# A change to a kernel

A Trainium2 kernel in raw Bass. Each change is traced through the code before it is run; then its result is given, and at the end why.

## The inputs

From the reference program:

~~~python
kernel_name = 'mk_gnn_ffn_d2_gnn_r32_20dd61'
~~~

The reference program's inputs, by name, type and shape:

~~~text
x: float32 [3125, 256]
src: int32 [53125]
dst: int32 [53125]
edge_attr_4: float32 [53125, 4]
edge_attr_8: float32 [53125, 8]
node_vec1: float32 [3125, 1]
L0_gnn_eps: float32 [1]
L0_gnn_W1: float32 [256, 512]
L0_gnn_b1: float32 [512]
L0_gnn_W2: float32 [512, 256]
L0_gnn_b2: float32 [256]
L0_gnn_gamma: float32 [256]
L0_gnn_beta: float32 [256]
L0_ffn_gate_w: float32 [256, 16]
L0_ffn_gate_b: float32 [16]
L0_ffn_w1: float32 [16, 256, 512]
L0_ffn_b1: float32 [16, 512]
L0_ffn_w2: float32 [16, 512, 256]
L0_ffn_b2: float32 [16, 256]
L0_ffn_gamma: float32 [256]
L0_ffn_beta: float32 [256]
L1_gnn_sc_w0: float32 [64, 64]
L1_gnn_sc_w1: float32 [64, 64]
L1_gnn_lin1_w0: float32 [64, 64]
L1_gnn_lin1_w1: float32 [64, 64]
L1_gnn_fc_w1: float32 [8, 64]
L1_gnn_fc_w2: float32 [64, 256]
L1_gnn_lin2_w00: float32 [64, 64]
L1_gnn_lin2_w01: float32 [64, 64]
L1_gnn_lin2_w10: float32 [64, 64]
L1_gnn_lin2_w11: float32 [64, 64]
L1_ffn_W1: float32 [256, 1024]
L1_ffn_b1: float32 [1024]
L1_ffn_Wg: float32 [1024, 8]
L1_ffn_bg: float32 [8]
L1_ffn_Wd: float32 [8, 1024, 256]
L1_ffn_bd: float32 [8, 256]
~~~

## The kernel

This version passes the check below. Parts that the changes do not touch are left out, as marked.

~~~python
from contextlib import ExitStack
import math
import concourse.bass as bass
from concourse import mybir
N, D = 3125, 256
E = 53125
P = 125
T = N // P
G = 5
NG = T // G
W = G * P
CUTS = [(0, 313), (313, W)]
# ... lines 13 to 15 left out
REC = 16
# ... lines 17 to 19 left out
SLOTS = 8
NEB = -(-NEB // SLOTS) * SLOTS
TOK = 128
# ... lines 23 to 26 left out
MUL = 64
INV_MUL = 1.0 / math.sqrt(MUL)
SILU_NORM = 1.679
# ... lines 30 to 37 left out
class Phase:
# ... lines 39 to 51 left out
    def sb(self, name, shape, dt=F32):
        return self.ctx.enter_context(self.nc.sbuf_tensor(f"{self.name}_{name}", shape, dt))
    def ps(self, name, shape, dt=F32):
        return self.ctx.enter_context(self.nc.psum_tensor(f"{self.name}_ps_{name}", shape, dt))
    def sem(self, name):
        self.taken.append(self.nc.alloc_semaphore(f"{self.name}_{name}"))
        return self.taken[-1]
    def sems(self, name, n):
        return [self.sem(f"{name}{j}") for j in range(n)]
def load_inputs(nc, k):
    with Phase(nc, "load") as ph:
# ... lines 63 to 65 left out
        loaded, zeroed, made = ph.sem("loaded"), ph.sem("zeroed"), ph.sem("made")
# ... lines 67 to 123 left out
def pass_on(eng, gate):
    eng.sem_inc(gate, 1)
# ... lines 126 to 131 left out
        self.out_done, self.gate = ph.sem("ln_out_done"), ph.sem("ln_gate")
# ... lines 133 to 172 left out
        def sb(name, shape, dt=F32):
            return held.enter_context(nc.sbuf_tensor(f"edges_{name}", shape, dt))
        e = Kept()
        e.rec = sb("rec", [128, EC, REC])
        e.onehot = sb("onehot", [128, ER, T, EG], BF16)
# ... lines 178 to 271 left out
def place_edges(nc, k, e):
    BG = T * EG
    with Phase(nc, "place") as ph:
# ... lines 275 to 287 left out
        rank_ready, rank_read, staged = ph.sem("rank_ready"), ph.sem("rank_read"), ph.sem("staged")
        scattered = ph.sems("scattered", G)
        tail_made, stored, tail_stored, gate = ph.sem("tail_made"), ph.sem("stored"), ph.sem("tail_stored"), ph.sem("gate")
# ... lines 291 to 385 left out
def row(buf, at, lo=0, hi=None, parts=P):
    return buf[0:parts, ds(at, 1), lo:hi].rearrange("p o d -> p (o d)")
def sum_neighbours(nc, k):
    with Phase(nc, "sum") as ph:
        rec = [ph.sb(f"rec{s}", [128, 2, REC]) for s in range(SLOTS)]
        got = [[ph.sb(f"got{s}{u}", [128, D]) for u in range(2)] for s in range(SLOTS)]
        onehot = [ph.sb(f"onehot{s}", [128, 2, P]) for s in range(SLOTS)]
        ps_sum = [ph.ps(f"sum{s}", [128, D]) for s in range(SLOTS)]
        rec_in, got_in = ph.sems("rec_in", SLOTS), ph.sems("got_in", SLOTS)
        summed, added = ph.sem("summed"), ph.sem("added")
        masked, gate = ph.sem("masked"), ph.sem("gate")
        block = ph.ctx.enter_context(nc.Block())
        @block.sync
        def _(sp):
            sp.sem_inc(summed, SLOTS)
            with sp.Fori(0, NEB // SLOTS) as i:
                for s in range(SLOTS):
                    n = i * SLOTS + s
                    start = sp.value_load(k.block_start[0:1, ds(n, 1)], min_val=0, max_val=E)
                    sp.wait_ge(summed, n + 1)
# ... lines 406 to 409 left out
        def _(pool):
            with pool.Fori(0, NEB // SLOTS) as i:
                for s in range(SLOTS):
                    pool.wait_ge(rec_in[s], i * 16 + 16)
                    pass_on(pool, gate)
                    for u in range(2):
                        pool.indirect_dma_start(
                            got[s][u][:, :], None, k.xn_dram,
                            bass.IndirectOffsetOnAxis(ap=rec[s][:, u, SRC:SRC + 1].bitcast(U32), axis=0)).then_inc(got_in[s], 16)
        @block.tensor
        def _(pe):
            with pe.Fori(0, NEB // SLOTS) as i:
                for s in range(SLOTS):
                    n = i * SLOTS + s
                    pe.wait_ge(added, n + 1)
                    pe.wait_ge(masked, n * 2 + 2)
# ... lines 426 to 428 left out
                    last.then_inc(summed, 1)
        @block.vector
        def _(dve):
            dve.memset(k.agg[:, :, 0:D], 0.0).then_inc(added, SLOTS)
            def add_sum(n, s):
                tile = dve.value_load(k.block_tile[0:1, ds(n, 1)], min_val=0, max_val=T - 1)
                dve.wait_ge(summed, n + 1 + SLOTS)
                dve.wait_ge(added, n + SLOTS)
                dve.tensor_tensor(row(k.agg, tile, 0, D), ps_sum[s][0:P, :], row(k.agg, tile, 0, D), ALU.add)\
                   .then_inc(added, 1)
            def turn(i, first=False):
                for s in range(SLOTS):
                    n = i * SLOTS + s
                    dve.wait_ge(rec_in[s], i * 16 + 16)
                    for u in range(2):
                        dve.tensor_scalar(onehot[s][:, u, :], k.iota[:, 0:P], k.block_node[:, ds(n, 1)],
                                          rec[s][:, u, DST:DST + 1], ALU.add, ALU.is_equal).then_inc(masked, 1)
# ... lines 446 to 451 left out
def gin_mlp(nc, k):
    HID = 512
    HC = HID // 128
    with Phase(nc, "gin") as ph:
# ... lines 456 to 458 left out
        hid = ph.sb("hid", [128, HC, W])
# ... lines 460 to 462 left out
        scale, shift = ph.sb("scale", [128, 2]), ph.sb("shift", [128, 2])
# ... lines 464 to 466 left out
        w_in = ph.sem("w_in")
        h_made, turned, kept = ph.sem("h_made"), ph.sem("turned"), ph.sem("kept")
        hid_sum, hid_made, out_sum, out_made = ph.sem("hid_sum"), ph.sem("hid_made"), ph.sem("out_sum"), ph.sem("out_made")
        step, bn_std = ph.sem("step"), ph.sem("bn_std")
        bn_made, bn_turned, x_made, gate = ph.sem("bn_made"), ph.sem("bn_turned"), ph.sem("x_made"), ph.sem("gate")
        block = ph.ctx.enter_context(nc.Block())
        @block.sync
        def _(sp):
            sp.dma_start(w1[:, :, :], k.L0_gnn_W1.rearrange("(c p) h -> p c h", p=128)).then_inc(w_in, 16)
            sp.dma_start(w2[:, :, :], k.L0_gnn_W2.rearrange("(c p) h -> p c h", p=128)).then_inc(w_in, 16)
        @block.vector
        def _(dve):
            dve.sem_inc(turned, G)
            with dve.Fori(0, NG) as i:
                for j in range(G):
                    dve.wait_ge(turned, i * G + j + 1)
                    pass_on(dve, gate)
                    dve.scalar_tensor_tensor(h[0:P, j, :], row(k.xn_sb, i * G + j), k.eps[0:P, 0:1], row(k.agg, i * G + j, 0, D),
                                             ALU.mult, ALU.add).then_inc(h_made, 1)
# ... lines 486 to 504 left out
            with dve.Fori(0, NG) as i:
                for m in range(2):
                    dve.wait_ge(bn_turned, i * G + 1)
                    pass_on(dve, gate)
                    dve.tensor_scalar(bn[:, m, :], h2[:, m, ds(i, 1), :].rearrange("p o w -> p (o w)"), scale[:, m:m + 1],
                                      shift[:, m:m + 1], ALU.mult, ALU.add).then_inc(bn_made, 1)
                for j in range(G):
                    dve.wait_ge(bn_turned, i * G + j + 2)
                    pass_on(dve, gate)
                    dve.tensor_tensor(row(k.x_sb, i * G + j), ps_t[j % 2][0:P, :, :].rearrange("p m w -> p (m w)"),
                                      row(k.x_sb, i * G + j), ALU.add).then_inc(x_made, 1)
        @block.scalar
        def _(act):
            with act.Fori(0, NG) as i:
                for j in range(G):
                    act.wait_ge(turned, i * G + j + 1 + G)
                    act.wait_ge(hid_sum, i * 2 * HC + 1)
                    pass_on(act, gate)
                    act.activation(h_t[:, :, j * P:(j + 1) * P], ps_t[j % 2][:, :, 0:P], ACT.Copy).then_inc(kept, 1)
                for c, (a, b) in enumerate(CUTS):
                    for m in range(HC):
                        act.wait_ge(hid_sum, i * 2 * HC + c * HC + m + 2)
                        act.wait_ge(out_sum, i * 4 + 1)
                        pass_on(act, gate)
                        act.activation(hid[:, m, a:b], ps_h[(c * HC + m) % 4][:, 0:b - a], ACT.Relu,
                                       bias=k.cols[:, GNN_B1 + m:GNN_B1 + m + 1]).then_inc(hid_made, 1)
# ... lines 531 to 539 left out
        def _(pe):
            pe.wait_ge(w_in, 32)
            pe.sem_inc(hid_sum, 1)
            pe.sem_inc(out_sum, 1)
            pe.sem_inc(bn_turned, 1)
            pe.sem_inc(kept, 2)
            pe.sem_inc(x_made, 2)
            with pe.Fori(0, NG) as i:
                for j in range(G):
                    pe.wait_ge(h_made, i * G + j + 1)
                    pe.wait_ge(kept, i * G + j + 1)
                    for m in range(2):
                        last = pe.transpose(ps_t[j % 2][:, m, 0:P], h[0:P, j, m * 128:(m + 1) * 128], k.ident[0:P, 0:P])
                    last.then_inc(turned, 1)
                pe.wait_ge(kept, i * G + G + 2)
                for c, (a, b) in enumerate(CUTS):
                    for m in range(HC):
                        n = c * HC + m
                        if c:
                            pe.wait_ge(hid_made, i * 2 * HC + n - 3)
# ... lines 560 to 562 left out
                        last.then_inc(hid_sum, 1)
                for c, (a, b) in enumerate(CUTS):
                    for m in range(2):
                        pe.wait_ge(hid_made, i * 2 * HC + 2 * HC)
                        for q in range(HC):
                            last = pe.matmul(ps_h[2 * c + m][:, 0:b - a], w2[:, q, m * 128:(m + 1) * 128], hid[:, q, a:b],
                                             start=(q == 0), stop=(q == HC - 1))
                        last.then_inc(out_sum, 1)
                pe.wait_ge(out_made, i * 4 + 4)
            with pe.Fori(0, NG) as i:
                pe.wait_ge(bn_made, i * 2 + 2)
                for j in range(G):
                    pe.wait_ge(x_made, i * G + j + 1)
                    for m in range(2):
                        last = pe.transpose(ps_t[j % 2][0:P, m, :], bn[:, m, j * P:(j + 1) * P], k.ident[:, :])
                    last.then_inc(bn_turned, 1)
class Experts:
    def __init__(self, nc, ctx, name, n, picks, hid, own_w1):
# ... lines 581 to 587 stand in the diff
        self.prob = sb("prob", [128, self.cols])
        self.slot_i = sb("slot_i", [128, self.cols], I32)
        self.block_expert = sb("block_expert", [128, self.blocks], I32)
        self.rows = nc.dram_tensor(f"{name}_rows", [self.blocks * TOK, D], F32, kind="Internal").ap()
        self.results = nc.dram_tensor(f"{name}_results", [self.blocks * TOK, D], F32, kind="Internal").ap()
def pick_slots(nc, k, m):
    n, cols = m.n, m.cols
    width = n * cols
    cuts = [(a, min(a + 400, width)) for a in range(0, width, 400)]
    chunks = [(c, min(128, width - c)) for c in range(0, width, 128)]
    with Phase(nc, f"{m.name}_slots") as ph:
        totals = ph.sb("totals", [128, len(chunks)])
        totals_b = ph.sb("totals_b", [128, len(chunks), 128])
        base, rank = ph.sb("base", [128, n, cols]), ph.sb("rank", [128, n, cols])
        start_e, count_e = ph.sb("start_e", [128, n + 1]), ph.sb("count_e", [128, n])
        blk_n, blk_end = ph.sb("blk_n", [128, n]), ph.sb("blk_end", [128, 2, n])
        pad = ph.sb("pad", [128, n])
        cmp, blk_f = ph.sb("cmp", [128, m.blocks, n]), ph.sb("blk_f", [128, m.blocks])
        slot_f = ph.sb("slot_f", [128, cols])
        zeros = ph.sb("zeros", [128, 4, D])
        ps_tot = ph.ps("tot", [128, len(chunks)])
        ps_base = [ph.ps(f"base{c}", [128, 400]) for c in range(len(cuts))]
        ps_rank = [ph.ps(f"rank{c}", [128, 400]) for c in range(len(cuts))]
# ... lines 611 to 613 left out
        flat = m.onehot[:, :, :].rearrange("p e c -> p (e c)")
# ... lines 615 to 618 left out
        def _(sp):
            sp.wait_ge(zero_made, 1)
            for at in range(0, m.blocks, 4):
                c = min(4, m.blocks - at)
                sp.dma_start(m.rows[at * TOK:(at + c) * TOK, :].rearrange("(p c) d -> p c d", c=c),
                             zeros[:, 0:c, :]).then_inc(zero_stored, 16)
            sp.wait_ge(zero_stored, 16 * -(-m.blocks // 4))
        @block.tensor
        def _(pe):
            for c, (at, w) in enumerate(chunks):
                last = pe.matmul(ps_tot[0:w, c:c + 1], flat[0:P, at:at + w], k.ones[0:P, 0:1], start=True, stop=True)
            last.then_inc(tot_ready, 1)
            for c, (a, b) in enumerate(cuts):
# ... lines 632 to 640 left out
        def _(dve):
# ... lines 642 to 647 left out
            for c, (at, w) in enumerate(chunks):
                chain(dve.tensor_copy(totals[0:w, c:c + 1], ps_tot[0:w, c:c + 1]))
                dve.tensor_copy(totals_b[0:w, c, :], totals[0:w, c:c + 1].to_broadcast([w, 128])).then_inc(totb_ready, 1)
# ... lines 651 to 681 left out
def send_rows(nc, k, m):
    with Phase(nc, f"{m.name}_send") as ph:
        row_st, idx_st = ph.sb("row_st", [128, G, D]), ph.sb("idx_st", [128, G, m.picks], I32)
        staged, gate = ph.sem("staged"), ph.sem("gate")
# ... lines 686 to 688 left out
        def _(dve):
            def stage(i, first=False):
                for j in range(G):
# ... lines 692 to 694 left out
                    dve.tensor_copy(row_st[0:P, j, :], row(k.xn_sb, i * G + j)).then_inc(staged, 1)
                    dve.tensor_copy(idx_st[0:P, j, :], m.slot_i[0:P, ds((i * G + j) * m.picks, m.picks)]).then_inc(staged, 1)
# ... lines 697 to 700 left out
        def _(pool):
            with pool.Fori(0, NG) as i:
                for j in range(G):
                    pool.wait_ge(staged, i * 2 * G + 2 * j + 2)
# ... lines 705 to 710 left out
def run_experts(nc, k, m, w1_dram, w2_dram, bias_row, function):
    HC = m.hid // 128
    S = 4
    with Phase(nc, f"{m.name}_run") as ph:
# ... lines 715 to 719 left out
        hid = [ph.sb(f"hid{b}", [128, HC, TOK]) for b in range(2)]
# ... lines 721 to 726 left out
        turned, kept, hid_sum, hid_made, res_sum, res_made = (
            ph.sem(x) for x in ("turned", "kept", "hid_sum", "hid_made", "res_sum", "res_made"))
        gate = ph.sem("gate")
# ... lines 730 to 752 left out
        def _(pe):
# ... lines 754 to 757 left out
            def hidden(n, i, s, b, banks_used=True):
                pe.wait_ge(kept, n + 1)
# ... lines 760 to 845 left out
def route_first(nc, k, m):
    with Phase(nc, "route0") as ph:
# ... lines 848 to 855 left out
        w_in, turned, kept, logit_sum = ph.sem("w_in"), ph.sem("turned"), ph.sem("kept"), ph.sem("logit_sum")
        spread, step, diff_made, ratio_made = ph.sem("spread"), ph.sem("step"), ph.sem("diff_made"), ph.sem("ratio_made")
        gate = ph.sem("gate")
        block = ph.ctx.enter_context(nc.Block())
        STEPS = 2 + 2 * G + 5
# ... lines 861 to 864 left out
        def _(dve):
            with dve.Fori(0, NG) as i:
                at = [i * STEPS]
# ... lines 868 to 919 left out
def combine(nc, k, m, bias_dram, norm):
    K = m.picks
    with Phase(nc, f"{m.name}_combine") as ph:
# ... lines 923 to 925 left out
        got = ph.sb("got", [128, G, K, D])
# ... lines 927 to 935 left out
        bias_sum, z_made, zn_made, stored, gate = (ph.sem(x) for x in ("bias_sum", "z_made", "zn_made", "stored", "gate"))
# ... lines 937 to 956 left out
        def _(dve):
            with dve.Fori(0, NG) as i:
                for j in range(G):
                    dve.tensor_copy(idx_st[0:P, j, :], m.slot_i[0:P, ds((i * G + j) * K, K)]).then_inc(idx_made, 1)
                for j in range(G):
                    cols = ds((i * G + j) * K, K)
                    dve.tensor_tensor(mix[0:P, j, :, :], m.onehot[0:P, :, cols],
                                      m.prob[0:P, cols].unsqueeze(1).to_broadcast([P, m.n, K]), ALU.mult).then_inc(mix_made, 1)
# ... lines 965 to 996 left out
        def _(act):
            with act.Fori(0, NG) as i:
                for j in range(G):
                    act.wait_ge(mix_turned, i * G + j + 1)
                    pass_on(act, gate)
                    act.activation(mix_t[:, j, :], ps_m[j % 2][0:m.n, 0:P], ACT.Copy).then_inc(mix_kept, 1)
# ... lines 1003 to 1005 left out
        def _(pe):
            pe.wait_ge(bias_in, 16)
            pe.sem_inc(mix_kept, 2)
            def tiles(i, first=False):
                for j in range(G):
                    pe.wait_ge(mixed, i * G + j + 1)
                    pe.wait_ge(mix_kept, i * G + j + 1)
                    pe.transpose(ps_m[j % 2][0:m.n, 0:P], mix_w[0:P, j, :], k.ident[0:P, 0:P]).then_inc(mix_turned, 1)
# ... lines 1014 to 1023 left out
def edge_table(nc, k):
    with Phase(nc, "table") as ph:
        ln = LayerNorm(ph)
        raw = ph.sb("raw", [128, 2, 2, 128])
# ... lines 1028 to 1033 left out
        raw_zero, raw_in, w_made = ph.sem("raw_zero"), ph.sem("raw_in"), ph.sem("w_made")
        apart, turned, kept, made, y_made, added = (ph.sem(x) for x in ("apart", "turned", "kept", "made", "y_made", "added"))
        stored, gate = ph.sem("stored"), ph.sem("gate")
        block = ph.ctx.enter_context(nc.Block())
        @block.gpsimd
        def _(pool):
            pool.memset(raw[:, :, :, :], 0.0).then_inc(raw_zero, 1)
        @block.sync
        def _(sp):
            sp.wait_ge(raw_zero, 1)
            for which, (w0, w1) in enumerate([(k.L1_gnn_lin1_w0, k.L1_gnn_lin1_w1), (k.L1_gnn_sc_w0, k.L1_gnn_sc_w1)]):
                sp.dma_start(raw[0:MUL, which, 0, 0:MUL], w0).then_inc(raw_in, 16)
                sp.dma_start(raw[MUL:128, which, 0, MUL:128], w1).then_inc(raw_in, 16)
                sp.dma_start(raw[0:MUL, which, 1, 0:MUL], w1).then_inc(raw_in, 16)
                sp.dma_start(raw[MUL:128, which, 1, MUL:128], w1).then_inc(raw_in, 16)
# ... lines 1049 to 1055 left out
        def _(dve):
            dve.wait_ge(raw_in, 128)
            dve.tensor_scalar(w[:, 0, :, :], raw[:, 0, :, :], INV_MUL, None, ALU.mult).then_inc(w_made, 1)
            dve.tensor_scalar(w[:, 1, :, :], raw[:, 1, :, :], INV_MUL * C_S, None, ALU.mult).then_inc(w_made, 1)
            with dve.Fori(0, NG) as i:
                ln_vector(dve, ln, i, lambda j: row(k.x_sb, i * G + j), lambda j: xs[0:P, j, :])
                for j in range(G):
                    dve.wait_ge(made, i * G + j + 1)
                    pass_on(dve, gate)
                    x, a = row(k.x_sb, i * G + j), k.node_a[0:P, ds(i * G + j, 1)]
                    dve.scalar_tensor_tensor(x[:, 0:MUL], ps_s[j % 2][0:P, 0:MUL], a, x[:, 0:MUL], ALU.mult, ALU.add).then_inc(added, 1)
                    dve.scalar_tensor_tensor(vectors_apart(x), ps_s[j % 2][0:P, MUL:D].rearrange("p (c u) -> p c u", c=3), a,
                                             vectors_apart(x), ALU.mult, ALU.add).then_inc(added, 1)
        @block.scalar
        def _(act):
            def tiles(i, first=False):
                ln_scalar(act, k, ln, i)
                for j in range(G):
                    act.wait_ge(ln.out_done, i * G + j + 1)
                    act.activation(xq[0:P, j, 0:MUL], xs[0:P, j, 0:MUL], ACT.Copy).then_inc(apart, 1)
                    act.activation(xq[0:P, j, MUL:D].rearrange("p (c u) -> p c u", c=3), vectors_apart(xs[0:P, j, :]), ACT.Copy)\
                       .then_inc(apart, 1)
                for j in range(G):
                    act.wait_ge(turned, i * G + j + 1)
                    act.activation(x_t[:, j, :, :], ps_t[j % 2][:, :, 0:P], ACT.Copy).then_inc(kept, 1)
                for j in range(G):
                    act.wait_ge(made, i * G + j + 1)
                    if not first:
                        act.wait_ge(stored, i * 16)
                    pass_on(act, gate)
                    act.activation(y[0:P, j, :], ps_y[j % 2][0:P, :], ACT.Copy, scale=k.node_a[0:P, ds(i * G + j, 1)])\
# ... lines 1087 to 1091 left out
        def _(pe):
            pe.wait_ge(w_made, 2)
            pe.sem_inc(kept, 2)
            def tiles(i, first=False):
                for j in range(G):
                    pe.wait_ge(apart, (i * G + j) * 2 + 2)
                    pe.wait_ge(kept, i * G + j + 1)
                    for q in range(2):
                        last = pe.transpose(ps_t[j % 2][:, q, 0:P], xq[0:P, j, q * 128:(q + 1) * 128], k.ident[0:P, 0:P])
                    last.then_inc(turned, 1)
                for j in range(G):
                    pe.wait_ge(kept, i * G + j + 3)
                    if not first or j >= 2:
                        pe.wait_ge(y_made, i * G + j - 1)
                        pe.wait_ge(added, (i * G + j - 1) * 2)
                    for which, ps in enumerate((ps_y, ps_s)):
                        for q in range(2):
                            last = pe.matmul(ps[j % 2][0:P, q * 128:(q + 1) * 128], x_t[:, j, q, :], w[:, which, q, :],
                                             start=True, stop=True)
                    last.then_inc(made, 1)
            tiles(0, first=True)
            with pe.Fori(1, NG) as i:
# ... lines 1114 to 1146 stand in the diff
                    start = sp.value_load(k.block_start[0:1, ds(n, 1)], min_val=0, max_val=E)
                    if not first:
                        sp.wait_ge(summed, n - SLOTS + 1)
                        pass_on(sp, gate)
                    sp.dma_start(rec[s][:, :, :], k.recs[ds(start, EB), :].rearrange("(p u) w -> p u w", u=2))\
                      .then_inc(rec_in[s], 16)
            turn(0, first=True)
            with sp.Fori(1, turns) as i:
                turn(i)
        @block.gpsimd
        def _(pool):
            with pool.Fori(0, turns) as i:
                for s in range(SLOTS):
                    pool.wait_ge(rec_in[s], i * 16 + 16)
                    pass_on(pool, gate)
                    for u in range(2):
                        pool.indirect_dma_start(
                            got[s][:, u, :, :].rearrange("p k v -> p (k v)"), None, k.y_dram,
# ... lines 1165 to 1182 stand in the diff
                    n, b = i * SLOTS + s, s % 2
# ... lines 1184 to 1198 stand in the diff
                        add_up(n - 2, b)
            turn(0, first=True)
            with pe.Fori(1, turns) as i:
                turn(i)
            pe.wait_ge(msg_made, NEB - 2)
            weigh(NEB - 1, 1)
            pe.wait_ge(added, NEB - 3)
            add_up(NEB - 2, 0)
            pe.wait_ge(added, NEB - 2)
            add_up(NEB - 1, 1)
        @block.scalar
        def _(act):
            def turn(i, first=False):
                for s in range(SLOTS):
                    n, b = i * SLOTS + s, s % 2
# ... lines 1214 to 1245 stand in the diff
                    dve.wait_ge(rec_in[s], i * 16 + 16)
                    if not first or s >= 2:
                        dve.wait_ge(summed, n - 1)
                    for u in range(2):
                        dve.tensor_scalar(onehot[b][:, u, :], k.iota[:, 0:P], k.block_node[:, ds(n, 1)],
                                          rec[s][:, u, DST:DST + 1], ALU.add, ALU.is_equal).then_inc(masked, 1)
# ... lines 1252 to 1271 stand in the diff
            with dve.Fori(1, turns) as i:
                turn(i)
            add_sum(NEB - 1, 1)
# ... lines 1275 to 1296 stand in the diff
                for j in range(G):
                    dve.wait_ge(turned, i * G + j + 1)
                    pass_on(dve, gate)
                    dve.tensor_copy(tile[0:P, j, :, :].rearrange("p k v -> p (k v)"), row(k.agg, i * G + j)).then_inc(staged, 1)
                for j in range(G):
                    dve.wait_ge(made, i * G + j + 1)
                    pass_on(dve, gate)
                    x, a = row(k.x_sb, i * G + j), k.node_a[0:P, ds(i * G + j, 1)]
                    dve.scalar_tensor_tensor(x[:, 0:MUL], ps_o[j % 2][0:P, 0:MUL], a, x[:, 0:MUL], ALU.mult, ALU.add).then_inc(added, 1)
                    dve.scalar_tensor_tensor(vectors_apart(x), ps_o[j % 2][0:P, MUL:D].rearrange("p (c u) -> p c u", c=3), a,
                                             vectors_apart(x), ALU.mult, ALU.add).then_inc(added, 1)
        @block.scalar
        def _(act):
            with act.Fori(0, NG) as i:
                for j in range(G):
                    act.wait_ge(turned, i * G + j + 1 + G)
                    act.activation(tile_t[:, j, :, :], ps_t[j % 2][:, :, 0:P], ACT.Copy).then_inc(kept, 1)
        @block.tensor
        def _(pe):
            pe.wait_ge(w_made, 1)
            pe.sem_inc(kept, 2)
            def tiles(i, first=False):
                for j in range(G):
                    pe.wait_ge(staged, i * G + j + 1)
                    pe.wait_ge(kept, i * G + j + 1)
                    for q in range(4):
                        last = pe.transpose(ps_t[j % 2][:, q, 0:P], tile[0:P, j, q, :], k.ident[0:P, 0:P])
                    last.then_inc(turned, 1)
                for j in range(G):
# ... lines 1326 to 1334 stand in the diff
                tiles(i)
def route_second(nc, k, m):
    HC = m.hid // 128
    with Phase(nc, "route1") as ph:
        ln = LayerNorm(ph)
        w1, wg = ph.sb("w1", [128, 2, m.hid]), ph.sb("wg", [128, HC, m.n])
        xs, x_t, hid = ph.sb("xs", [128, G, D]), ph.sb("x_t", [128, 2, W]), ph.sb("hid", [128, HC, W])
        logit, top, top_i = ph.sb("logit", [128, G, m.n]), ph.sb("top", [128, G, 8]), ph.sb("top_i", [128, G, 8], U32)
        top_f, total = ph.sb("top_f", [128, G]), ph.sb("total", [128, G])
        shifted, expd = ph.sb("shifted", [128, G, m.n]), ph.sb("expd", [128, G, m.n])
        ps_t = [ph.ps(f"t{s}", [128, 2, 128]) for s in range(2)]
        ps_h = [ph.ps(f"h{s}", [128, 512]) for s in range(4)]
        ps_l = ph.ps("l", [128, G, m.n])
        w_in, turned, kept, hid_sum, hid_made, logit_sum = (
            ph.sem(x) for x in ("w_in", "turned", "kept", "hid_sum", "hid_made", "logit_sum"))
        spread, step, shift_made, exp_made, gate = (ph.sem(x) for x in ("spread", "step", "shift_made", "exp_made", "gate"))
        block = ph.ctx.enter_context(nc.Block())
        STEPS = 1 + 2 * G + 4
        H2 = 2 * HC
        @block.sync
        def _(sp):
            sp.dma_start(w1[:, :, :], k.L1_ffn_W1.rearrange("(c p) h -> p c h", p=128)).then_inc(w_in, 16)
            sp.dma_start(wg[:, :, :], k.L1_ffn_Wg.rearrange("(c p) h -> p c h", p=128)).then_inc(w_in, 16)
        @block.vector
        def _(dve):
            with dve.Fori(0, NG) as i:
                at = [i * STEPS]
                def chain(ins):
                    at[0] = at[0] + 1
                    ins.then_inc(step, 1)
                    dve.wait_ge(step, at[0])
                    pass_on(dve, gate)
                ln_vector(dve, ln, i, lambda j: row(k.x_sb, i * G + j), lambda j: xs[0:P, j, :])
                dve.wait_ge(logit_sum, i * G + G)
                chain(dve.tensor_tensor(logit[0:P, :, :], ps_l[0:P, :, :], k.bg[0:P, :].unsqueeze(1).to_broadcast([P, G, m.n]), ALU.add))
# ... lines 1370 to 1373 left out
                dve.tensor_tensor(shifted[0:P, :, :], logit[0:P, :, :], top[0:P, :, 0:1].to_broadcast([P, G, m.n]), ALU.subtract)\
# ... lines 1375 to 1378 left out
                chain(dve.tensor_tensor(m.onehot[0:P, :, ds(i * G, G)], top_f[0:P, :].unsqueeze(1).to_broadcast([P, m.n, G]),
                                        k.iota[0:P, 0:m.n].unsqueeze(2).to_broadcast([P, m.n, G]), ALU.is_equal))
        @block.scalar
        def _(act):
            with act.Fori(0, NG) as i:
                ln_scalar(act, k, ln, i)
                for j in range(G):
                    act.wait_ge(ln.out_done, i * G + j + 1)
                    pass_on(act, gate)
                    act.activation(row(k.xn_sb, i * G + j), xs[0:P, j, :], ACT.Copy).then_inc(spread, 1)
                    act.wait_ge(turned, i * G + j + 1)
                    pass_on(act, gate)
                    act.activation(x_t[:, :, j * P:(j + 1) * P], ps_t[j % 2][:, :, 0:P], ACT.Copy).then_inc(kept, 1)
                for c, (a, b) in enumerate(CUTS):
                    for h in range(HC):
                        act.wait_ge(hid_sum, i * H2 + c * HC + h + 1)
                        act.activation(hid[:, h, a:b], ps_h[h % 4][:, 0:b - a], ACT.Gelu,
                                       bias=k.cols[:, FFN1_B1 + h:FFN1_B1 + h + 1]).then_inc(hid_made, 1)
# ... lines 1397 to 1399 left out
        def _(pe):
            pe.wait_ge(w_in, 32)
            pe.sem_inc(kept, 2)
            pe.sem_inc(hid_made, 4)
            with pe.Fori(0, NG) as i:
                for j in range(G):
                    pe.wait_ge(ln.out_done, i * G + j + 1)
                    pe.wait_ge(kept, i * G + j + 1)
                    for q in range(2):
                        last = pe.transpose(ps_t[j % 2][:, q, 0:P], xs[0:P, j, q * 128:(q + 1) * 128], k.ident[0:P, 0:P])
                    last.then_inc(turned, 1)
                pe.wait_ge(kept, i * G + G + 2)
                for c, (a, b) in enumerate(CUTS):
                    for h in range(HC):
                        pe.wait_ge(hid_made, i * H2 + c * HC + h + 1)
# ... lines 1415 to 1417 left out
                        last.then_inc(hid_sum, 1)
                pe.wait_ge(hid_made, i * H2 + H2 + 4)
# ... lines 1420 to 1439 left out
        def sb(name, shape, dt=F32):
            return ctx.enter_context(nc.sbuf_tensor(name, shape, dt))
        k.x_sb = sb("x_sb", [128, T, D])
        k.xn_sb = sb("xn_sb", [128, T, D])
        k.ident = sb("ident", [128, 128])
# ... lines 1445 to 1512 left out
~~~

## The check

Each version is built for the chip and then run in the instruction-level simulator with its race detector on. The run must end, and the outputs must be finite and agree with the reference within bounds. A version can fail by a data race, a semaphore race, a deadlock, NaN or inf, wrong values, a read of memory that it has not written, or a refusal by the build. The simulator fills memory that was never written with NaN and refuses most reads of bytes that still belong to an earlier tile. The race detector takes semaphore waits and drains, with what follows from them, as order. Queue order serves between TensorE's matmuls and transposes, except in the row-tile case below; on another engine it does not order a compute instruction's write after an earlier compute instruction's read, whatever the distance. It also counts as data races, when nothing orders them, two engines on one PSUM bank and 32-partition quadrant, reads included; two matmuls from different row tiles of one tiling mode into one bank and quadrant; and two Pool instructions in which different Q7 cores both read or both write the same 16 partitions, the cores being counted from each operand's start partition. A wait on an engine's compute instruction covers its earlier compute instructions. Most reads of SBUF or PSUM bytes last written under another tensor's name are refused, padding included.

## Change 1, to the kernel above

~~~diff
--- before.py
+++ after.py
@@ -581,7 +581,7 @@
         self.name, self.n, self.picks, self.hid, self.own_w1 = name, n, picks, hid, own_w1
         self.cols = T * picks
         self.blocks = (N * picks + n * (TOK - 1)) // TOK
-        self.blocks += self.blocks % 2
+        self.blocks += -self.blocks % 4
         def sb(what, shape, dt=F32):
             return ctx.enter_context(nc.sbuf_tensor(f"{name}_{what}", shape, dt))
         self.onehot = sb("onehot", [128, n, self.cols], BF16)
@@ -1114,33 +1114,34 @@
                 tiles(i)
 def sum_messages(nc, k):
     with Phase(nc, "msg") as ph:
-        fc1, fc2_raw, fc2 = ph.sb("fc1", [8, 64]), ph.sb("fc2_raw", [64, D]), ph.sb("fc2", [64, D])
+        fc1, fc2_raw, fc2 = ph.sb("fc1", [2 * REC, 128]), ph.sb("fc2_raw", [128, D]), ph.sb("fc2", [128, 4, MUL])
         rec = [ph.sb(f"rec{s}", [128, 2, REC]) for s in range(SLOTS)]
         got = [ph.sb(f"got{s}", [128, 2, 4, MUL]) for s in range(SLOTS)]
-        onehot = [ph.sb(f"onehot{s}", [128, 2, P]) for s in range(2)]
-        attr_t = [ph.sb(f"attr_t{s}", [8, 2 * 128]) for s in range(2)]
-        hid = [ph.sb(f"hid{s}", [64, 2 * 128]) for s in range(2)]
-        scaled = [ph.sb(f"scaled{s}", [128, 2, 4, MUL]) for s in range(2)]
-        part = [ph.sb(f"part{s}", [128, 2, 3, MUL]) for s in range(2)]
-        cross = [ph.sb(f"cross{s}", [128, 2, MUL]) for s in range(2)]
-        dot = [ph.sb(f"dot{s}", [128, 2, MUL]) for s in range(2)]
-        msg = [ph.sb(f"msg{s}", [128, 2, 4, 2, MUL]) for s in range(2)]
-        ps_e = [ph.ps(f"e{s}", [128, 512]) for s in range(2)]
-        ps_w = [ph.ps(f"w{s}", [128, 2, 4, MUL]) for s in range(2)]
-        ps_z = [ph.ps(f"z{s}", [128, 2 * D]) for s in range(2)]
+        onehot = [ph.sb(f"onehot{b}", [128, 2, P]) for b in range(2)]
+        onehot_ea0 = [ph.sb(f"onehot_ea0{b}", [128, 2, P]) for b in range(2)]
+        attr_t = [ph.sb(f"attr_t{b}", [2 * REC, 128]) for b in range(2)]
+        hid = [ph.sb(f"hid{b}", [128, 128]) for b in range(2)]
+        part = [ph.sb(f"part{b}", [128, 2, 3, MUL]) for b in range(2)]
+        dot = [ph.sb(f"dot{b}", [128, 2, MUL]) for b in range(2)]
+        msg = [ph.sb(f"msg{b}", [128, 2, 9, MUL]) for b in range(2)]
+        ps_e = [ph.ps(f"e{b}", [128, 512]) for b in range(2)]
+        ps_w = [ph.ps(f"w{b}", [128, 2, 8, MUL]) for b in range(2)]
+        ps_z = [ph.ps(f"z{b}", [128, 2, D]) for b in range(2)]
         w_in, w_made = ph.sem("w_in"), ph.sem("w_made")
         rec_in, got_in = ph.sems("rec_in", SLOTS), ph.sems("got_in", SLOTS)
         attr_turned, attr_kept, hid_sum, hid_made, w_sum = (
             ph.sem(x) for x in ("attr_turned", "attr_kept", "hid_sum", "hid_made", "w_sum"))
-        scaled_made, masked, msg_step, msg_made, summed, added = (
-            ph.sem(x) for x in ("scaled_made", "masked", "msg_step", "msg_made", "summed", "added"))
-        cleared, gate = ph.sem("cleared"), ph.sem("gate")
+        ea0_made, part_made, masked, msg_step, msg_made, summed, added = (
+            ph.sem(x) for x in ("ea0_made", "part_made", "masked", "msg_step", "msg_made", "summed", "added"))
+        fc1_zero, cleared, gate = ph.sem("fc1_zero"), ph.sem("cleared"), ph.sem("gate")
         block = ph.ctx.enter_context(nc.Block())
         turns = NEB // SLOTS
         @block.sync
         def _(sp):
-            sp.dma_start(fc1[:, :], k.L1_gnn_fc_w1).then_inc(w_in, 16)
-            sp.dma_start(fc2_raw[:, :], k.L1_gnn_fc_w2).then_inc(w_in, 16)
+            sp.wait_ge(fc1_zero, 1)
+            for u in range(2):
+                sp.dma_start(fc1[REC * u:REC * u + 8, 64 * u:64 * u + 64], k.L1_gnn_fc_w1).then_inc(w_in, 16)
+                sp.dma_start(fc2_raw[64 * u:64 * u + 64, :], k.L1_gnn_fc_w2).then_inc(w_in, 16)
             def turn(i, first=False):
                 for s in range(SLOTS):
                     n = i * SLOTS + s
@@ -1165,18 +1166,21 @@
                             bass.IndirectOffsetOnAxis(ap=rec[s][:, u, SRC:SRC + 1].bitcast(U32), axis=0)).then_inc(got_in[s], 16)
         @block.tensor
         def _(pe):
-            pe.wait_ge(w_made, 1)
+            pe.wait_ge(w_made, 4)
             def weigh(n, b):
                 pe.wait_ge(hid_made, n + 1)
                 for u in range(2):
-                    last = pe.matmul(ps_w[b][:, u, :, :].rearrange("p k v -> p (k v)"), hid[b][:, u * 128:(u + 1) * 128],
-                                     fc2[:, :], start=True, stop=True)
+                    last = pe.matmul(ps_w[b][:, u, 0:4, :].rearrange("p k v -> p (k v)"), hid[b][64 * u:64 * u + 64, :],
+                                     fc2[64 * u:64 * u + 64, :, :].rearrange("p k v -> p (k v)"), start=True, stop=True)
                 last.then_inc(w_sum, 1)
             def add_up(n, b):
+                pe.wait_ge(ea0_made, 2 * n + 2)
                 pe.wait_ge(msg_made, n + 1)
-                for u in range(2):
-                    last = pe.matmul(ps_z[b][0:P, :], onehot[b][:, u, :], msg[b][:, u, :, :, :].rearrange("p k h v -> p (k h v)"),
-                                     start=(u == 0), stop=(u == 1))
+                for h, mask in enumerate((onehot_ea0[b], onehot[b])):
+                    for u in range(2):
+                        last = pe.matmul(ps_z[b][0:P, h, :], mask[:, u, :],
+                                         msg[b][:, u, 4 * h:4 * h + 4, :].rearrange("p k v -> p (k v)"),
+                                         start=(u == 0), stop=(u == 1))
                 last.then_inc(summed, 1)
             def turn(i, first=False):
                 for s in range(SLOTS):
@@ -1184,15 +1188,14 @@
                     pe.wait_ge(rec_in[s], i * 16 + 16)
                     if not first or s >= 2:
                         pe.wait_ge(hid_made, n - 1)
-                    for u in range(2):
-                        last = pe.transpose(ps_e[b][0:8, u * 128:(u + 1) * 128], rec[s][:, u, 0:8], k.ident[:, :])
-                    last.then_inc(attr_turned, 1)
+                    pe.transpose(ps_e[b][0:2 * REC, 0:128], rec[s][:, :, :].rearrange("p u w -> p (u w)"), k.ident[:, :])\
+                      .then_inc(attr_turned, 1)
                     if not first or s >= 1:
                         if not first or s >= 3:
                             pe.wait_ge(msg_made, n - 2)
                         weigh(n - 1, 1 - b)
                     pe.wait_ge(attr_kept, n + 1)
-                    pe.matmul(ps_e[b][0:64, 256:512], fc1[:, :], attr_t[b][:, :], start=True, stop=True).then_inc(hid_sum, 1)
+                    pe.matmul(ps_e[b][:, 128:256], fc1[:, :], attr_t[b][:, :], start=True, stop=True).then_inc(hid_sum, 1)
                     if not first or s >= 2:
                         if not first or s >= 4:
                             pe.wait_ge(added, n - 3)
@@ -1214,32 +1217,41 @@
                     act.wait_ge(attr_turned, n + 1)
                     if not first or s >= 2:
                         act.wait_ge(w_sum, n - 1)
-                    act.activation(attr_t[b][:, :], ps_e[b][0:8, 0:256], ACT.Copy).then_inc(attr_kept, 1)
+                    act.activation(attr_t[b][:, :], ps_e[b][0:2 * REC, 0:128], ACT.Copy).then_inc(attr_kept, 1)
                     act.wait_ge(hid_sum, n + 1)
-                    act.activation(hid[b][:, :], ps_e[b][0:64, 256:512], ACT.Silu, scale=1.0 / math.sqrt(8)).then_inc(hid_made, 1)
+                    act.activation(hid[b][:, :], ps_e[b][:, 128:256], ACT.Silu, scale=1.0 / math.sqrt(8)).then_inc(hid_made, 1)
+                    act.wait_ge(masked, 2 * n + 2)
+                    pass_on(act, gate)
+                    for u in range(2):
+                        act.activation(onehot_ea0[b][:, u, :], onehot[b][:, u, :], ACT.Copy, scale=rec[s][:, u, 8:9])\
+                           .then_inc(ea0_made, 1)
                     act.wait_ge(got_in[s], i * 32 + 32)
                     if not first or s >= 2:
                         act.wait_ge(msg_made, n - 1)
                     pass_on(act, gate)
                     for u in range(2):
-                        act.activation(scaled[b][:, u, :, :], got[s][:, u, :, :], ACT.Copy, scale=rec[s][:, u, 8:9])\
-                           .then_inc(scaled_made, 1)
+                        for c in range(3):
+                            last = act.activation(part[b][:, u, c, :], got[s][:, u, 1 + c, :], ACT.Copy,
+                                                  scale=rec[s][:, u, 9 + c:10 + c])
+                    last.then_inc(part_made, 1)
             turn(0, first=True)
             with act.Fori(1, turns) as i:
                 turn(i)
         @block.vector
         def _(dve):
             dve.memset(k.agg[:, :, :], 0.0).then_inc(cleared, 1)
-            dve.wait_ge(w_in, 32)
-            dve.tensor_scalar(fc2[:, :], fc2_raw[:, :], SILU_NORM / 8.0, None, ALU.mult).then_inc(cleared, 1)
-            dve.wait_ge(cleared, 2)
-            dve.tensor_scalar(fc2[:, MUL:2 * MUL], fc2[:, MUL:2 * MUL], 1.0 / math.sqrt(3.0), None, ALU.mult).then_inc(w_made, 1)
+            dve.memset(fc1[:, :], 0.0).then_inc(fc1_zero, 1)
+            dve.wait_ge(w_in, 64)
+            for at, (which, factor) in enumerate([(0, 1.0), (2, 1.0), (1, 1.0 / math.sqrt(3.0)), (3, 1.0)]):
+                dve.tensor_scalar(fc2[:, at, :], fc2_raw[:, which * MUL:(which + 1) * MUL], SILU_NORM / 8.0 * factor, None, ALU.mult)\
+                   .then_inc(w_made, 1)
             def add_sum(n, b, any_before=True):
                 tile = dve.value_load(k.block_tile[0:1, ds(n, 1)], min_val=0, max_val=T - 1)
                 dve.wait_ge(summed, n + 1)
                 if any_before:
                     dve.wait_ge(added, n)
-                dve.tensor_tensor(row(k.agg, tile), ps_z[b][0:P, :], row(k.agg, tile), ALU.add).then_inc(added, 1)
+                dve.tensor_tensor(row(k.agg, tile), ps_z[b][0:P, :, :].rearrange("p h v -> p (h v)"), row(k.agg, tile), ALU.add)\
+                   .then_inc(added, 1)
             def turn(i, first=False):
                 for s in range(SLOTS):
                     n, b = i * SLOTS + s, s % 2
@@ -1252,20 +1264,17 @@
                     w, y, m = ps_w[b], got[s], msg[b]
                     ea1 = rec[s][:, :, 9:12].unsqueeze(3).to_broadcast([128, 2, 3, MUL])
                     dve.wait_ge(got_in[s], i * 32 + 32)
-                    dve.tensor_tensor(part[b][:, :, :, :], y[:, :, 1:4, :], ea1, ALU.mult).then_inc(msg_step, 1)
                     dve.wait_ge(w_sum, n + 1)
-                    dve.tensor_tensor(cross[b][:, :, :], w[:, :, 2, :], y[:, :, 0, :], ALU.mult).then_inc(msg_step, 1)
-                    dve.wait_ge(msg_step, n * 3 + 1)
+                    dve.tensor_tensor(m[:, :, 0:9:8, :], w[:, :, 0:2, :], y[:, :, 0:1, :].to_broadcast([128, 2, 2, MUL]), ALU.mult)\
+                       .then_inc(msg_step, 1)
+                    dve.wait_ge(part_made, n + 1)
                     pass_on(dve, gate)
                     dve.tensor_reduce(dot[b][:, :, :], part[b][:, :, :, :].rearrange("p u c v -> p u v c"), AX.X, ALU.add)\
                        .then_inc(msg_step, 1)
-                    dve.wait_ge(scaled_made, 2 * n + 2)
-                    dve.tensor_tensor(m[:, :, 0, 0, :], w[:, :, 0, :], scaled[b][:, :, 0, :], ALU.mult)
-                    dve.tensor_tensor(m[:, :, 1:4, 1, :], w[:, :, 3, :].unsqueeze(2).to_broadcast([128, 2, 3, MUL]),
-                                      scaled[b][:, :, 1:4, :], ALU.mult)
-                    dve.wait_ge(msg_step, n * 3 + 3)
-                    dve.tensor_tensor(m[:, :, 1:4, 0, :], cross[b][:, :, :].unsqueeze(2).to_broadcast([128, 2, 3, MUL]), ea1, ALU.mult)
-                    dve.tensor_tensor(m[:, :, 0, 1, :], w[:, :, 1, :], dot[b][:, :, :], ALU.mult).then_inc(msg_made, 1)
+                    dve.tensor_tensor(m[:, :, 1:4, :], w[:, :, 3:4, :].to_broadcast([128, 2, 3, MUL]), y[:, :, 1:4, :], ALU.mult)
+                    dve.wait_ge(msg_step, n * 2 + 2)
+                    dve.tensor_tensor(m[:, :, 5:8, :], m[:, :, 8:9, :].to_broadcast([128, 2, 3, MUL]), ea1, ALU.mult)
+                    dve.tensor_tensor(m[:, :, 4, :], w[:, :, 2, :], dot[b][:, :, :], ALU.mult).then_inc(msg_made, 1)
                     if not first or s >= 1:
                         add_sum(n - 1, 1 - b, any_before=not first or s >= 2)
             turn(0, first=True)
@@ -1275,22 +1284,25 @@
 def update_nodes(nc, k):
     FACTOR = C_X / math.sqrt(20.0) / math.sqrt(2 * MUL)
     with Phase(nc, "update") as ph:
-        raw, w = ph.sb("raw", [128, 2, MUL]), ph.sb("w", [128, 2, MUL])
+        raw, w = ph.sb("raw", [128, 4, 128]), ph.sb("w", [128, 4, 128])
         tile = ph.sb("tile", [128, G, 4, 128])
         tile_t = ph.sb("tile_t", [128, G, 4, P])
         ps_t = [ph.ps(f"t{s}", [128, 4, 128]) for s in range(2)]
         ps_o = [ph.ps(f"o{s}", [128, D]) for s in range(2)]
-        raw_in, w_made, staged, turned, kept, made, added, gate = (
-            ph.sem(x) for x in ("raw_in", "w_made", "staged", "turned", "kept", "made", "added", "gate"))
+        raw_zero, raw_in, w_made, staged, turned, kept, made, added, gate = (
+            ph.sem(x) for x in ("raw_zero", "raw_in", "w_made", "staged", "turned", "kept", "made", "added", "gate"))
         block = ph.ctx.enter_context(nc.Block())
         @block.sync
         def _(sp):
-            for q, (wa, wb) in enumerate([(k.L1_gnn_lin2_w00, k.L1_gnn_lin2_w01), (k.L1_gnn_lin2_w10, k.L1_gnn_lin2_w11)]):
-                sp.dma_start(raw[0:MUL, q, :], wa).then_inc(raw_in, 16)
-                sp.dma_start(raw[MUL:128, q, :], wb).then_inc(raw_in, 16)
+            w00, w01, w10, w11 = k.L1_gnn_lin2_w00, k.L1_gnn_lin2_w01, k.L1_gnn_lin2_w10, k.L1_gnn_lin2_w11
+            sp.wait_ge(raw_zero, 1)
+            for q, (wa, wb) in enumerate([(w00, w11), (w11, w11), (w01, w10), (w10, w10)]):
+                sp.dma_start(raw[0:MUL, q, 0:MUL], wa).then_inc(raw_in, 16)
+                sp.dma_start(raw[MUL:128, q, MUL:128], wb).then_inc(raw_in, 16)
         @block.vector
         def _(dve):
-            dve.wait_ge(raw_in, 64)
+            dve.memset(raw[:, :, :], 0.0).then_inc(raw_zero, 1)
+            dve.wait_ge(raw_in, 128)
             dve.tensor_scalar(w[:, :, :], raw[:, :, :], FACTOR, None, ALU.mult).then_inc(w_made, 1)
             dve.sem_inc(turned, G)
             with dve.Fori(0, NG) as i:
@@ -1326,9 +1338,10 @@
                     pe.wait_ge(kept, i * G + j + 3)
                     if not first or j >= 2:
                         pe.wait_ge(added, (i * G + j - 1) * 2)
-                    for q in range(4):
-                        last = pe.matmul(ps_o[j % 2][0:P, q * MUL:(q + 1) * MUL], tile_t[:, j, q, :], w[:, min(q, 1), :],
-                                         start=True, stop=True)
+                    for h in range(2):
+                        for q in (h, h + 2):
+                            last = pe.matmul(ps_o[j % 2][0:P, h * 128:(h + 1) * 128], tile_t[:, j, q, :], w[:, q, :],
+                                             start=(q == h), stop=(q == h + 2))
                     last.then_inc(made, 1)
             tiles(0, first=True)
             with pe.Fori(1, NG) as i:
~~~

### Trace

1. Hunks in order.
- H1: `self.blocks` rounds up to a multiple of 4; sizes `block_expert`, `rows`, `results`, `cmp`.
- H2: `sum_messages` buffers: `fc1` [32,128], `fc2_raw` [128,256], `fc2` [128,4,64], new `onehot_ea0`, `attr_t` [32,128], `hid` [128,128], `msg` [128,2,9,64], `ps_w` [128,2,8,64], `ps_z` [128,2,256]; new semaphores `ea0_made`, `part_made`, `fc1_zero`; four weight DMAs on `w_in`.
- H3: PE waits `w_made` 4; `weigh` uses partition halves; `add_up` runs two groups.
- H4: one transpose of all 32 record columns; `fc1` matmul into `ps_e[b][:, 128:256]`.
- H5: ACT writes `onehot_ea0` and `part`; DVE zeroes `fc1` and builds `fc2` in four pieces; the wait on `cleared` goes.
- H6: DVE message arithmetic, `msg_step` at two a block.
- H7, H8: `update_nodes` block-diagonal weights, `raw_zero`, paired matmuls.

2. H1. `-self.blocks % 4` is `(-blocks) % 4`, adding 0 to 3 blocks, and a multiple of 4 stays even. The zeroing loop `range(0, m.blocks, 4)` covers every row. The consumer in `run_experts` (`S = 4`) is left out.

3. PSUM. `ps_e`: 2048 B × 2 = 2 banks. `ps_w`: 2·8·64·4 = 4096 B × 2 = 4 banks. `ps_z`: 2048 B × 2 = 2 banks. The sum is 16384 B, exactly the 8 banks; every size is a whole number of banks. SBUF: `scaled` and `cross` (5120 B) go, `onehot_ea0` adds 2000 B, `msg` adds 1024 B, so the phase shrinks.

4. `weigh`: do two row tiles share a bank? u = 0 reads partitions 0:64 and u = 1 reads 64:128, different row tiles. The Trainium skill, "TensorE: Matmul & The Clock Gate", requires the tile row to match the operands' start partition; `hid` and `fc2` both start at 64u. Outputs `ps_w[b][:, u, 0:4, :]` start at byte 0 and byte 2048, separate banks. Each bank always receives the same u, so no bank sees two row tiles.

5. `fc1` set-up. The memset increments `fc1_zero`; SP waits 1, then writes `fc1[0:8, 0:64]` and `fc1[16:24, 64:128]`. Four DMAs give `w_in` 64, the only value waited on. DVE then raises `w_made` to 4, which PE waits on, so PE follows the memset and the DMAs. `fc2_raw` is written on both halves.

6. The dropped `dve.wait_ge(cleared, 2)`: is the `k.agg` memset still ordered before the first `add_sum`? `add_sum(0)` waits `summed` ≥ 1 from PE, PE started after `w_made` 4, and those DVE instructions follow the memset. A wait on an engine's compute instruction covers its earlier compute instructions, which closes it.

7. ACT, `onehot_ea0[b]` of block n. It waits `masked` ≥ 2n+2 (2, 4, … ), two increments a block. The DVE mask of n waits `summed` ≥ n−1, that is `add_up(n-2)`, the last reader of `onehot_ea0[b]`. Overwrite of `onehot[b]` at n+2 waits `summed` ≥ n+1, and `add_up(n)` waits `ea0_made` 2n+2, so ACT's read is finished. `rec[s]` and `got[s]` are refilled after `summed` ≥ n+1, which follows `ea0_made` and `msg_made`, the latter behind `part_made`. `part[b]` is rewritten after `msg_made` ≥ n−1, covering the reduce of n−2.

8. Cycle? PE turn n: transpose n, `weigh(n-1)`, `fc1` matmul n, `add_up(n-2)`. ACT in turn n blocks on `masked` 2n+2, which needs `add_up(n-2)`, which needs `ea0_made` and `msg_made` of n−2 and `added` n−3. None needs ACT past `attr_kept` n+1. `weigh(n-1)` needs `hid_made` n, issued before ACT's mask wait in turn n−1, and `msg_made` n−2. DVE turn n needs `w_sum` n+1 from PE turn n+1, whose transpose needs only `hid_made` n. At the tail `weigh(NEB-1)` follows the loop, as `dve.wait_ge(w_sum, NEB)` needs. No cycle forms.

9. DVE messages. `0:9:8` picks slots 0 and 8. `msg_step` is 2n+2 after the product and the reduce (2, 4, …, 2·NEB), and the wait orders the reads of slot 8 and `dot`. Slots 0 to 7 are all written. `msg[b]` is rewritten behind `summed` n−1; `ps_w[b]` behind `msg_made` n−1. Each instruction has one PSUM input. DVE alone reads `ps_w` and `ps_z`, ACT alone `ps_e`. In `ps_e[b]` the transpose of n waits `hid_made` n−1 and the matmul waits `attr_kept` n+1.

10. Values. `fc2` order is (w0, w2, w1/√3, w3). Half h = 0 holds w0·y0 and w3·y_c under the mask times `rec[8]`; h = 1 holds w1·dot and w2·y0·ea1. `agg` becomes [A0, B1, B2, B3, C0, D1, D2, D3]. Formerly the pairs were (A0, C0) with (w00, w01) and (D_c, B_c) with (w10, w11). Now q = 0 is (A0, B1) with (w00, w11), q = 2 is (C0, D1) with (w01, w10), summed into columns 0:128; q = 1, 3 give (B2, B3) with w11 and (D2, D3) with w10 into 128:256. This matches. The groups in `ps_z` and `ps_o` run one after the other, so the second `start` clears bits of a finished group and leaves its data. `raw_in` reaches 8·16 = 128.

11. The wider transpose: what do the extra record columns do? PE used to transpose `rec[s][:, u, 0:8]`; now it takes all 16 columns of both records. Columns 0:8, 8 and 9:12 are attributes. Columns 12:16 contain at most `DST`, `SRC` (read as U32 bits) and unused room, at least two columns by count: 16 − 12 − 2. ACT copies `ps_e[b][0:32, 0:128]` to `attr_t`, and the `fc1` matmul contracts all 32 rows. Rows 8:16 and 24:32 meet zero weights, which cancels finite values only; 0 × NaN gives NaN in every `hid` column entry of that edge, then in `ps_w`, `msg` and `agg`.

12. Are those columns finite? `SRC` is below 3125, so its bits read as an fp32 subnormal, finite. `DST` is used as an fp32 scalar. For the unused columns, the writers of `e.rec` and `k.recs` (lines 178 to 271, 291 to 385) are left out. The printed facts: `rec[s][:, :, :]` is written whole by its DMA under its own name, and records were already moved at the full `REC` width. The same holds for records past the end, since `ds(start, EB)` runs with `start` up to `E` and a tail (`tail_made`, `tail_stored`) exists for it; their columns 0:12 already entered products. No printed line shows an unwritten column.

13. Weighing. Every new semaphore count agrees with its producer, the eight banks fit, the row tiles are split by bank, and the new layout matches the weights. The main open risk is NaN from unused record columns through the zero rows of `fc1` (step 11), decided by lines left out. The riskiest printed access is ACT's write of `onehot_ea0[b]` after PE's earlier read, closed by `act.wait_ge(masked, 2 * n + 2)` through `dve.wait_ge(summed, n - 1)`. The version is expected to pass, with NaN the likeliest failure otherwise.

Verdict before the run: it passes the check (chance of passing: 66 in 100).

### Result

The version passed the check.

## Why change 1 passed

A near version failed with a data race:

~~~text
PsumBankConflict: PSUM bank conflict (core 0): PE WRITE(msg_ps_w0) and the earlier PE WRITE(msg_ps_w0) both use PSUM bank 2, partitions 0-31, and nothing orders them: the earlier instruction is PE instruction #1957 and engine PE is only synchronized with PE instructions through #1955. PSUM collision: two Tensor Engine matmuls from different row tiles (stationary operands at SBUF partitions 0 and 64, tiling mode 64x128) write the same PSUM bank quadrant (partitions 0-127 and 0-127) without ordering. The PE array runs different row tiles of one tiling mode concurrently; on trn2 this is NRT error 1004 (PSUM_COLLISION) at 4 or more fp32 columns per matmul and silently wrong sums at 1-2 columns.
[cut]
~~~

From that version to this one:

~~~diff
--- before.py
+++ after.py
@@ -1126,5 +1126,5 @@
         msg = [ph.sb(f"msg{b}", [128, 2, 9, MUL]) for b in range(2)]
         ps_e = [ph.ps(f"e{b}", [128, 512]) for b in range(2)]
-        ps_w = [ph.ps(f"w{b}", [128, 2, 4, MUL]) for b in range(2)]
+        ps_w = [ph.ps(f"w{b}", [128, 2, 8, MUL]) for b in range(2)]
         ps_z = [ph.ps(f"z{b}", [128, 2, D]) for b in range(2)]
         w_in, w_made = ph.sem("w_in"), ph.sem("w_made")
@@ -1171,5 +1171,5 @@
                 pe.wait_ge(hid_made, n + 1)
                 for u in range(2):
-                    last = pe.matmul(ps_w[b][:, u, :, :].rearrange("p k v -> p (k v)"), hid[b][64 * u:64 * u + 64, :],
+                    last = pe.matmul(ps_w[b][:, u, 0:4, :].rearrange("p k v -> p (k v)"), hid[b][64 * u:64 * u + 64, :],
                                      fc2[64 * u:64 * u + 64, :, :].rearrange("p k v -> p (k v)"), start=True, stop=True)
                 last.then_inc(w_sum, 1)
~~~

The tightest place is `weigh`. The change moved its two matmuls onto partition halves, `hid[b][64 * u:64 * u + 64, :]` and `fc2[64 * u:64 * u + 64, :, :]`, so they come from different row tiles, and no wait stands between them. The Trainium skill, "PSUM — Partial Sum Buffer", states that two row tiles must not write one bank at once and that software must keep them apart; the message states the same rule.

In the near version `ps_w` was `[128, 2, 4, MUL]`: 2·4·64·4 = 2048 B, one bank. Both u wrote it, at bytes 0 and 1024, which matches the message: two PE writes to `msg_ps_w0`, bank 2, stationary operands at partitions 0 and 64. Before the change the same shape was safe, because both matmuls read `hid[b]` from partition 0, one row tile, where queue order serves.

The passing version pads to `[128, 2, 8, MUL]`, 4096 B, and writes `ps_w[b][:, u, 0:4, :]`. The step in u is 8·64·4 = 2048 B, so each row tile has its own bank. PSUM totals 2 + 4 + 2 = 8 banks. DVE reads only slots 0 to 3, never the padding. On the chip this was not run.

The trace in hindsight. The forecast was right. Step 4 decided it, placing u at byte 0 and byte 2048, and step 3 confirmed eight banks. No step that the verdict rests on is found false. Two sentences are too strong: step 9 gives each instruction one PSUM input, where the reduce and the product into slots 5 to 7 have none, and step 8 says the transpose needs only `hid_made`, where it also waits on `rec_in[s]`. Steps 2, 11 and 12 rested on left-out lines: the consumer in `run_experts` and the writers of the record columns. The result settles, for this check's inputs in the simulator, that columns 12:16 put no NaN through the zero rows of `fc1` and that the rounded `self.blocks` is consumed correctly. Step 13 named the write of `onehot_ea0[b]` as riskiest; the near version shows the bank split in `ps_w` was a place that broke.

To carry over. When a change moves neighbouring matmuls of one tiling mode onto different operand start partitions (0 and 64 here), compute the byte offset of each output and check that the row tiles land in different 2 KiB banks or 32-partition quadrants, or have a wait or an explicit drain between them.
